# A change to a kernel

A Trainium2 kernel in raw Bass. Each change is traced through the code before it is run; then its result is given, and at the end why.

## The inputs

From the reference program:

~~~python
kernel_name = 'mk_rec_standalone_d1_rec_r8_8d88cc'
_drawn_inputs = setup_inputs
def setup_inputs(seed: int=0):
    np.random.seed(seed)
    _w = jnp.asarray
    def _rec_inputs():
        import jax
        import jax.numpy as jnp
        _rk = jax.random.key(seed)
        r_x = -0.000125008 + 0.999885 * jax.random.normal(jax.random.fold_in(_rk, 1), (2048, 32, 64), jnp.float32)
        return r_x
    r_x = _rec_inputs()
    def _L0_rec_setup():
        import jax, jax.numpy as jnp
        import numpy as np
        B, N_FEAT, D = (2048, 32, 64)
        HID1, HID2, HOF = (1024, 512, 64)
        OUT = 1
        N_PAIRS = N_FEAT * (N_FEAT - 1) // 2
        EPS = 1e-05
        def _batchnorm(h, g, beta):
            m = jnp.mean(h, axis=0)
            v = jnp.var(h, axis=0)
            return g * (h - m) * jax.lax.rsqrt(v + EPS) + beta
        _IU, _JU = np.triu_indices(N_FEAT, k=1)
        key = jax.random.key(seed)
        ks = jax.random.split(key, 16)
        s = 0.02
        return {'x': jax.random.normal(ks[0], (B, N_FEAT, D), dtype=jnp.float32), 'W1': jax.random.normal(ks[1], (N_FEAT * D, HID1), dtype=jnp.float32) * s, 'b1': jnp.zeros((HID1,), jnp.float32), 'g1': jnp.ones((HID1,), jnp.float32), 'beta1': jnp.zeros((HID1,), jnp.float32), 'W2': jax.random.normal(ks[2], (HID1, HID2), dtype=jnp.float32) * s, 'b2': jnp.zeros((HID2,), jnp.float32), 'g2': jnp.ones((HID2,), jnp.float32), 'beta2': jnp.zeros((HID2,), jnp.float32), 'W3': jax.random.normal(ks[3], (HID2, HOF), dtype=jnp.float32) * s, 'b3': jnp.zeros((HOF,), jnp.float32), 'Wc': jax.random.normal(ks[4], (HOF + N_PAIRS, OUT), dtype=jnp.float32) * s, 'bc': jnp.zeros((OUT,), jnp.float32)}
    _L0_rec_all = _L0_rec_setup()
    _L0_rec_in = {k: v for k, v in _L0_rec_all.items() if k in ('W1', 'b1', 'g1', 'beta1', 'W2', 'b2', 'g2', 'beta2', 'W3', 'b3', 'Wc', 'bc')}
    del _L0_rec_all
    return {'r_x': r_x, 'L0_rec_W1': _L0_rec_in['W1'], 'L0_rec_b1': _L0_rec_in['b1'], 'L0_rec_g1': _L0_rec_in['g1'], 'L0_rec_beta1': _L0_rec_in['beta1'], 'L0_rec_W2': _L0_rec_in['W2'], 'L0_rec_b2': _L0_rec_in['b2'], 'L0_rec_g2': _L0_rec_in['g2'], 'L0_rec_beta2': _L0_rec_in['beta2'], 'L0_rec_W3': _L0_rec_in['W3'], 'L0_rec_b3': _L0_rec_in['b3'], 'L0_rec_Wc': _L0_rec_in['Wc'], 'L0_rec_bc': _L0_rec_in['bc']}
def setup_inputs(seed=0):
    import zlib
    import numpy as np
    out = dict(_drawn_inputs(seed))
    spreads = {'L0_rec_b1': (0.0, 2.0),
     'L0_rec_g1': (1.0, 0.6),
     'L0_rec_beta1': (0.0, 2.0),
     'L0_rec_b2': (0.0, 2.0),
     'L0_rec_g2': (1.0, 0.6),
     'L0_rec_beta2': (0.0, 0.8),
     'L0_rec_b3': (0.0, 2.0)}
    factors = {'L0_rec_W1': 2.777, 'L0_rec_W2': 2.77, 'L0_rec_W3': 2.716}
    for name, (base, spread) in spreads.items():
        noise = np.random.default_rng([zlib.crc32(name.encode()), seed]).standard_normal(out[name].shape)
        drawn = base * np.exp(spread * noise) if base else spread * noise
        out[name] = jnp.asarray(drawn.astype(out[name].dtype))
    for name, factor in factors.items():
        out[name] = (out[name] * factor).astype(out[name].dtype)
    return out
~~~

## The kernel

This version passes the check below. Lines that stand in the diff are not repeated here, as marked.

~~~python
import concourse.bass as bass
from concourse import mybir
from contextlib import ExitStack
FP32 = mybir.dt.float32
FP32R = mybir.dt.float32r
ALU = mybir.AluOpType
ACT = mybir.ActivationFunctionType
AX = mybir.AxisListType
P = 128
B, NF, D = 2048, 32, 64
F = NF * D
H1, H2, HO = 1024, 512, 64
EPS = 1e-5
NT = 512
TILES = B // NT
KT = F // P
DK = P // NF
HALF = H1 // 2
MT = HALF // P
K2 = H1 // P
# ... lines 21 to 27 stand in the diff
TURNED_EARLY = KT // 2
def build(nc, x, W1, b1, g1, beta1, W2, b2, g2, beta2, W3, b3, Wc, bc, out):
    ctx = ExitStack()
    with ctx:
        def sb(name, shape, dt=FP32):
            return ctx.enter_context(nc.sbuf_tensor(name, shape, dt))
        def sem(name):
            return ctx.enter_context(nc.semaphore(name))
        w_hl = sb("w_hl", [P, KT, 2, HALF], FP32R)
        x_hl = sb("x_hl", [P, HL_SLOTS, 2, NT], FP32R)
        xT = sb("xT", [P, XT_SLOTS, NT])
        x_raw = sb("x_raw", [P, BLKS, NT])
# ... lines 40 to 64 stand in the diff
        st2 = sb("st2", [P, M2, TILES, 6])
        mv1 = sb("mv1", [P, K2, 2])
        mv2 = sb("mv2", [P, M2, 2])
        ve = sb("ve", [P, K2])
        sd = sb("sd", [P, K2])
        r0 = sb("r0", [P, K2])
        nt = sb("nt", [P, K2])
# ... lines 72 to 82 stand in the diff
        ps_par = ps_m[:, 0:NPAR]
        ps_b2 = ps_m[:, 64:64 + M2]
# ... lines 85 to 92 stand in the diff
        pool_set = sem("pool_set")
        par_turned = sem("par_turned")
        par_ready = sem("par_ready")
        c_split = sem("c_split")
        c_built = sem("c_built")
        turned = sem("turned")
        x_hi = sem("x_hi")
        x_lo = sem("x_lo")
        w_hi = sem("w_hi")
        w_lo = sem("w_lo")
        pe_steps = sem("pe_steps")
        m_done = sem("m_done")
        prod_done = sem("prod_done")
# ... lines 106 to 126 stand in the diff
        dve_chain = sem("dve_chain")
# ... lines 128 to 134 stand in the diff
            return xT[:, k % XT_SLOTS, :]
        def load_x(eng, n, quarters):
            for q in quarters:
                eng.dma_start(x_raw[32 * q:32 * q + 32, :, :],
                              x_v[n, :, :, q * NT:(q + 1) * NT]).then_inc(x_loaded, 16)
# ... lines 140 to 145 stand in the diff
        @block.sync
        def _(sp):
            def load_w1(s, k):
                if s or k >= W_STAGE:
                    sp.wait_ge(w_hi, s * KT + k - W_STAGE + 1)
                    sp.wait_ge(w_lo, s * KT + k - W_STAGE + 1)
# ... lines 152 to 175 stand in the diff
        @block.gpsimd
        def _(pool):
            pool.memset(c_raw[:, :], 0.0).then_inc(pool_set, 1)
            pool.memset(ident[:, :], 0.0).then_inc(pool_set, 1)
            pool.memset(ones[:, :], 1.0).then_inc(pool_set, 1)
# ... lines 181 to 186 stand in the diff
                    pool.wait_ge(w_hi, s * KT + k + 1)
                    if s:
                        pool.wait_ge(pe_steps, steps - KT + k + 1)
                    pool.tensor_tensor(w_hl[:, k, 1, :], w_raw[:, k % W_STAGE, :],
                                       w_hl[:, k, 0, :].bitcast(FP32), ALU.subtract).then_inc(w_lo, 1)
# ... lines 192 to 212 stand in the diff
                    act.wait_ge(pe_steps, steps - KT + k + 1)
                act.copy(w_hl[:, k, 0, :], w_raw[:, k % W_STAGE, :]).then_inc(w_hi, 1)
            def hi_of_x(s, u, k, n_next, first=False):
                act.wait_ge(turned, u * KT + k + 1)
                if not (first and k < HL_SLOTS):
                    act.wait_ge(pe_steps, u * KT + k - HL_SLOTS + 1)
                act.copy(x_hl[:, k % HL_SLOTS, 0, :], turned_slot(s, k)).then_inc(x_hi, 1)
                if k == TURNED_EARLY + 1 and n_next is not None:
                    reload_x(act, u + 1, n_next, (2, 3))
            def relu1(s, u, n):
                for m in range(MT):
                    if m < MT - 1:
                        act.wait_ge(m_done, (u - 1) * (MT - 1) + m + 1)
                    else:
# ... lines 227 to 266 stand in the diff
                    if k >= K2 // 2:
                        act.wait_ge(h1_ready, 2 * TILES * MT)
                else:
                    act.wait_ge(pe_steps2, (n - 1) * K2 + k + 1)
                act.copy(w_hl[:, K2 + k, 0, :], h1[:, k, n, :]).then_inc(h_hi, 1)
            def relu2(n):
                for m in range(M2):
                    if m < M2 - 1:
                        act.wait_ge(m2_done, n * (M2 - 1) + m + 1)
# ... lines 276 to 284 stand in the diff
            for k in range(K2 // 2, K2):
                hi_of_h1(0, k, True)
# ... lines 287 to 303 stand in the diff
            pe.wait_ge(par_loaded, 96)
            pe.transpose(ps_par, par_rows[:, :], ident[0:NPAR, 0:NPAR]).then_inc(par_turned, 1)
            def three(acc, w_hi_ap, w_lo_ap, x_hi_ap, x_lo_ap, start, stop):
                pe.matmul(acc, w_hi_ap, x_hi_ap, start=start, stop=False)
                pe.matmul(acc, w_hi_ap, x_lo_ap, start=False, stop=False)
                return pe.matmul(acc, w_lo_ap, x_hi_ap, start=False, stop=stop)
            def step1(s, u, k, first_in_sweep):
                hi, lo = x_hl[:, k % HL_SLOTS, 0, :], x_hl[:, k % HL_SLOTS, 1, :]
                pe.wait_ge(x_hi, u * KT + k + 1)
                pe.wait_ge(x_lo, u * KT + k + 1)
                if first_in_sweep:
                    pe.wait_ge(w_hi, s * KT + k + 1)
                    pe.wait_ge(w_lo, s * KT + k + 1)
                for m in range(MT):
                    if k == 0 and not (s == 0 and first_in_sweep):
                        pe.wait_ge(h1_ready, (u - 1) * MT + m + 1)
                    cols = slice(m * P, (m + 1) * P)
                    mm = three(ps[m][:, :], w_hl[:, k, 0, cols], w_hl[:, k, 1, cols], hi, lo, k == 0, k == KT - 1)
                    if k == KT - 1 and m < MT - 1:
                        mm.then_inc(m_done, 1)
                if s == 0:
                    if first_in_sweep and k == 0:
                        pe.wait_ge(c_split, 2)
                    if not (first_in_sweep and k < 2):
                        pe.wait_ge(prod_done, u * KT + k - 1)
                    mm = three(ps[4 + k % 2][:, :], c_hl[:, 0, :], c_hl[:, 1, :], hi, lo, True, True)
                mm.then_inc(pe_steps, 1)
# ... lines 331 to 342 stand in the diff
            def step2(n, k, first, m_from=0, m_to=M2):
                pe.wait_ge(h_hi, n * K2 + k + 1)
                pe.wait_ge(h_lo, n * K2 + k + 1)
                if first:
                    pe.wait_ge(w2_hi, k + 1)
                    pe.wait_ge(w2_lo, k + 1)
                for m in range(m_from, m_to):
                    if k == 0:
                        if first:
                            pe.wait_ge(h1_ready, (2 * TILES - 1) * MT + m + 1)
                        else:
                            pe.wait_ge(h2_ready, (n - 1) * M2 + m + 1)
                    cols = slice(m * P, (m + 1) * P)
                    mm = three(ps[m][:, :], w_hl[:, k, 0, cols], w_hl[:, k, 1, cols],
                               w_hl[:, K2 + k, 0, :], w_hl[:, K2 + k, 1, :], k == 0, k == K2 - 1)
                    if k == K2 - 1 and (m < M2 - 1 or m_from):
                        mm.then_inc(m2_done, 1)
                    elif m == M2 - 1 and not m_from:
# ... lines 361 to 373 stand in the diff
                    step2(n, k, False)
# ... lines 375 to 386 stand in the diff
        @block.vector
        def _(dve):
            chain = [0]
            def link(ins):
                chain[0] += 1
                ins.then_inc(dve_chain, 1)
                dve.wait_ge(dve_chain, chain[0])
# ... lines 394 to 400 stand in the diff
                dve.wait_ge(c_split, 1)
                dve.tensor_tensor(c_hl[:, 1, :], c_full[:, :, :].rearrange("p j e -> p (j e)"),
                                  c_hl[:, 0, :].bitcast(FP32), ALU.subtract).then_inc(c_split, 1)
            def turn(s, u, k, first=False, after_a=False):
                if s == 1 and k >= XT_SLOTS:
                    dve.wait_ge(x_lo, u * KT + k - XT_SLOTS + 1)
                elif not first:
                    dve.wait_ge(x_lo, (u - 1) * KT + (k + XT_SLOTS if s == 1 and not after_a else k) + 1)
                    if s == 0 or after_a:
                        dve.wait_ge(prod_done, (u - 1) * KT + k + 1)
                if k == 0:
                    dve.wait_ge(x_loaded, (u + 1) * 64)
                dve.transpose(turned_slot(s, k),
                              x_raw[:, :, :].rearrange("p b (i d) -> p b i d", d=D)[:, :, :, DK * k:DK * k + DK]
                              ).then_inc(turned, 1)
            def lo_of_x(s, u, k, first=False):
                dve.wait_ge(x_hi, u * KT + k + 1)
                if not (first and k < HL_SLOTS):
                    dve.wait_ge(pe_steps, u * KT + k - HL_SLOTS + 1)
                dve.tensor_tensor(x_hl[:, k % HL_SLOTS, 1, :], turned_slot(s, k),
# ... lines 421 to 434 stand in the diff
                dve.bn_stats(st1[:, s * MT + m, n, :], h1[:, s * MT + m, n, :]).then_inc(st1_done, 1)
            def steps_of(s, u, n, first=False, last=False):
                for k in range(KT):
                    if k < LAG and (s == 0 and not first or s == 1 and first):
                        product(n - 1, KT + k - LAG)
                    elif k >= LAG and s == 0:
                        product(n, k - LAG)
                    lo_of_x(s, u, k, first and s == 0)
                    for kk in (2 * k + 1, 2 * k + 2):
                        if kk < KT:
                            turn(s, u, kk, first and s == 0, first and s == 1)
                    if k == KT - 1 and not last:
                        turn(s, u + 1, 0)
                    if k <= LAG and (s == 0 and not first or s == 1 and first):
                        add_up(n - 1, KT + k - LAG - 1)
                    elif k >= LAG + 2 and s == 0:
                        add_up(n, k - LAG - 1)
                    if HL_SLOTS <= k < HL_SLOTS + MT:
                        if not first:
                            stats1(s, u, n - 1, k - HL_SLOTS)
                        elif s:
# ... lines 456 to 461 stand in the diff
                dve.wait_ge(sd_ready, batch + 1)
                link(dve.reciprocal(r0[:, 0:w], sd[:, 0:w]))
                link(dve.tensor_tensor(nt[:, 0:w], r0[:, 0:w], r0[:, 0:w], ALU.mult))
                link(dve.tensor_tensor(nt[:, 0:w], nt[:, 0:w], ve[:, 0:w], ALU.mult))
                link(dve.tensor_scalar(nt[:, 0:w], nt[:, 0:w], -0.5, 1.5, ALU.mult, ALU.add))
                link(dve.tensor_tensor(nt[:, 0:w], nt[:, 0:w], r0[:, 0:w], ALU.mult))
                link(dve.tensor_tensor(a[:, lo:hi], nt[:, 0:w], g[:, lo:hi], ALU.mult))
                link(dve.tensor_tensor(nt[:, 0:w], mv[:, lo:hi, 0], a[:, lo:hi], ALU.mult))
# ... lines 470 to 478 stand in the diff
                                  ALU.subtract).then_inc(h_lo, 1)
            for s in range(2):
                if s == 0:
                    turn(0, 0, 0, first=True)
                steps_of(s, s * TILES, s * TILES, first=True)
# ... lines 484 to 489 stand in the diff
                        link(dve.tensor_reduce(w3c[:, m:m + 1], w3p[:, :], AX.X, ALU.add))
# ... lines 491 to 508 stand in the diff
                stats1(1, 2 * TILES, TILES - 1, m)
            dve.wait_ge(st1_done, 2 * TILES * MT)
            for m in range(MT, K2):
                link(dve.bn_aggr(mv1[:, m, :], st1[:, m, :, :].rearrange("p t s -> p (t s)")))
            fold_scale(g1_c, be1_c, mv1, a1, c1, MT, K2, 1).then_inc(a1_ready, 1)
# ... lines 514 to 519 stand in the diff
                dve.wait_ge(h2_ready, n * M2 + m + 1)
                return dve.bn_stats(st2[:, m, n, :], h2[:, m, :, n, :])
            with dve.Fori(1, TILES) as n:
                for k in range(K2 - 1):
                    lo_of_h1(n, k)
# ... lines 525 to 544 stand in the diff
def kernel(**inputs):
    import numpy as _np
    import concourse.bacc as _bacc
    from concourse import mybir as _mybir
    from concourse.bass_utils import run_bass_kernel_spmd as _run
    nc = _bacc.Bacc("TRN2", target_bir_lowering=False, num_devices=1)
    arrays, args = {}, []
    for name in _INS:
        a = _np.ascontiguousarray(inputs[name])
        arrays[f"in_{name}_dram"] = a
        args.append(nc.dram_tensor(f"in_{name}_dram", a.shape, _mybir.dt.from_np(a.dtype), kind="ExternalInput").ap())
    for i, (shape, dtype) in enumerate(_OUTS):
        dt = _mybir.dt.from_np(_np.dtype(dtype))
        args.append(nc.dram_tensor(f"out_{i}_dram", shape, dt, kind="ExternalOutput").ap())
    build(nc, *args)
    r = _run(nc, [arrays], core_ids=[0])
    got = tuple(r.results[0][f"out_{i}_dram"] for i in range(len(_OUTS)))
    return got[0]
~~~

## The check

Each version is built for the chip and then run in the instruction-level simulator with its race detector on. The run must end, and the outputs must be finite and agree with the reference within bounds. A version can fail by a data race, a semaphore race, a deadlock, NaN or inf, wrong values, a read of memory that it has not written, or a refusal by the build. The simulator fills memory that was never written with NaN and refuses most reads of bytes that still belong to an earlier tile. The race detector takes semaphore waits and drains, with what follows from them, as order. Queue order serves between TensorE's matmuls and transposes, except in the row-tile case below; on another engine it does not order a compute instruction's write after an earlier compute instruction's read, whatever the distance. It also counts as data races, when nothing orders them, two engines on one PSUM bank and 32-partition quadrant, reads included; two matmuls from different row tiles of one tiling mode into one bank and quadrant; and two Pool instructions in which different Q7 cores both read or both write the same 16 partitions, the cores being counted from each operand's start partition. A wait on an engine's compute instruction covers its earlier compute instructions. Most reads of SBUF or PSUM bytes last written under another tensor's name are refused, padding included.

## Change 1, to the kernel above

~~~diff
--- before.py
+++ after.py
@@ -21,7 +21,7 @@
 M2 = H2 // P
 XT_SLOTS = 8
 HL_SLOTS = 4
-W_STAGE = 4
+W_STAGE = 2
 BLKS = NT // 32
 COLS = B // P
 LAG = HL_SLOTS
@@ -40,25 +40,29 @@
         h1 = sb("h1", [P, K2, TILES, NT])
         w_raw = sb("w_raw", [P, W_STAGE, HALF])
         h2 = x_raw[:, :, :].rearrange("p (m t) (q n j) -> p m (t q) n j", m=M2, n=TILES, j=32)
-        pair_sum = h1[:, K2 - 1, :, :].rearrange("p t (q n j) -> p (t q) n j", n=TILES, j=32)
-        pair_prod = h1[:, K2 - 2, :, :]
-        ident = sb("ident", [P, P])
+        sum_in = sb("sum_in", [P, BLKS, TILES, 32])
+        c1w2 = x_raw[:, 0, :]
+        w2_raw = x_raw[:, 1:1 + K2, :]
+        pair_prod = h1[:, K2 - 1, :, :]
+        setup = h1[:, K2 - 2, :, :]
+        ident = setup[:, 0, 0:P]
+        c_full = setup[:, 0, P:2 * P].rearrange("p (j e) -> p j e", e=DK)
         ones = sb("ones", [P, P])
         c_raw = sb("c_raw", [P, NF])
         c_mask = sb("c_mask", [P, DK])
-        c_full = sb("c_full", [P, NF, DK])
         c_hl = sb("c_hl", [P, 2, P], FP32R)
         NPAR = 3 * K2 + 3 * M2
-        par_rows = sb("par_rows", [NPAR, P])
+        par_rows = setup[0:NPAR, 1, 0:P]
         par = sb("par", [P, NPAR])
         b1_c, g1_c, be1_c = (par[:, i * K2:(i + 1) * K2] for i in range(3))
         b2_c, g2_c, be2_c = (par[:, 3 * K2 + i * M2:3 * K2 + (i + 1) * M2] for i in range(3))
-        w3 = sb("w3", [P, M2, HO])
-        w3p = sb("w3p", [P, HO])
-        wc_b = sb("wc_b", [P, HO])
-        b3_b = sb("b3_b", [P, HO])
+        w3 = setup[:, 2, 0:M2 * HO].rearrange("p (m h) -> p m h", m=M2)
+        w3p, wc_b, b3_b = (setup[:, 3, i * HO:(i + 1) * HO] for i in range(3))
         bc_b = sb("bc_b", [P, 1])
         w3c = sb("w3c", [P, M2])
+        gw = sb("gw", [P, M2])
+        bw = sb("bw", [P, M2])
+        warm = sb("warm", [P, 1])
         k3 = sb("k3", [P, 1])
         kc = sb("kc", [P, 1])
         st1 = sb("st1", [P, K2, TILES, 6])
@@ -72,11 +76,9 @@
         a1 = sb("a1", [P, K2])
         c1 = sb("c1", [P, K2])
         b2f = sb("b2f", [P, M2])
-        a2 = sb("a2", [P, M2])
         v2 = sb("v2", [P, M2])
         s2 = sb("s2", [P, M2])
         s2s = sb("s2s", [P, 1])
-        y_pair = sb("y_pair", [P, COLS])
         y_sb = sb("y_sb", [P, COLS])
         ps = [ctx.enter_context(nc.psum_tensor(f"ps{i}", [P, NT], FP32)) for i in range(8)]
         ps_y, ps_m = ps[6], ps[7]
@@ -85,8 +87,8 @@
         ps_k = ps_m[:, 96:97]
         x_loaded = sem("x_loaded")
         w_loaded = [sem(f"w_loaded{i}") for i in range(W_STAGE)]
-        w2b_loaded = sem("w2b_loaded")
-        c_loaded = sem("c_loaded")
+        w2_loaded = sem("w2_loaded")
+        c_loaded = [sem("c_even_loaded"), sem("c_odd_loaded")]
         par_loaded = sem("par_loaded")
         l3_loaded = sem("l3_loaded")
         y_stored = sem("y_stored")
@@ -106,21 +108,21 @@
         sum_done = sem("sum_done")
         h1_ready = sem("h1_ready")
         st1_done = sem("st1_done")
-        yp_done = sem("yp_done")
-        yp_saved = sem("yp_saved")
         ve_ready = sem("ve_ready")
         sd_ready = sem("sd_ready")
         a1_ready = sem("a1_ready")
         w2_hi = sem("w2_hi")
         w2_lo = sem("w2_lo")
+        c1w2_added = sem("c1w2_added")
         h_hi = sem("h_hi")
         h_lo = sem("h_lo")
         pe_steps2 = sem("pe_steps2")
         b2_done = sem("b2_done")
+        consts_ready = sem("consts_ready")
         b2_ready = sem("b2_ready")
         m2_done = sem("m2_done")
         h2_ready = sem("h2_ready")
-        v2_ready = sem("v2_ready")
+        h2_added = sem("h2_added")
         s2_ready = sem("s2_ready")
         y_done = sem("y_done")
         y_ready = sem("y_ready")
@@ -128,7 +130,8 @@
         x_v = x.rearrange("(n j g) i d -> n j g (i d)", n=TILES, j=32)
         w1_v = W1.rearrange("(i t e) n -> t i e n", t=KT, e=DK)
         steps = TILES * KT
-        VE = [K2 // 2, K2 // 2, M2 - 1, 1]
+        VE = [K2 // 2, K2 // 2] + [1] * M2
+        AT_W2 = list(range(TURNED_EARLY + 1, KT, 2))
         def turned_slot(s, k):
             if s == 0 and k >= XT_SLOTS:
                 return h1[:, MT + (k - XT_SLOTS) // TILES, (k - XT_SLOTS) % TILES, :]
@@ -140,6 +143,14 @@
         def reload_x(eng, u, n, quarters):
             eng.wait_ge(turned, u * KT)
             load_x(eng, n, quarters)
+        def load_c(eng, odd):
+            eng.wait_ge(pool_set, 1)
+            for i in range(odd, NF - 1, 2):
+                at = HO + i * (2 * NF - i - 1) // 2
+                src = Wc[at:at + NF - 1 - i, :].rearrange("a o -> o a").to_broadcast([DK, NF - 1 - i])
+                eng.dma_start(c_raw[DK * i:DK * i + DK, i + 1:NF], src).then_inc(c_loaded[odd], 16)
+        def flat(tile):
+            return tile.rearrange("p g n j -> p (g n j)")
         def by_rows(tile):
             return tile.rearrange("p (g j) -> p g j", j=32)
         block = ctx.enter_context(nc.Block())
@@ -152,24 +163,29 @@
                 sp.dma_start(w_raw[:, k % W_STAGE, :],
                              w1_v[k, :, :, s * HALF:(s + 1) * HALF]).then_inc(w_loaded[k % W_STAGE], 16)
             for s in range(2):
-                if s == 0:
-                    load_x(sp, 0, (0, 1))
                 for k in range(KT):
                     load_w1(s, k)
+                    if s == 0 and k == 0:
+                        load_x(sp, 0, (0, 1))
+                    if s == 0 and k == W_STAGE - 1:
+                        for i, v in enumerate((b1, g1, beta1)):
+                            sp.dma_start(par_rows[i * K2:(i + 1) * K2, :],
+                                         v.rearrange("(m p) -> m p", p=P)).then_inc(par_loaded, 16)
+                        for i, v in enumerate((b2, g2, beta2)):
+                            sp.dma_start(par_rows[3 * K2 + i * M2:3 * K2 + (i + 1) * M2, :],
+                                         v.rearrange("(m p) -> m p", p=P)).then_inc(par_loaded, 16)
                     if k == TURNED_EARLY + W_STAGE:
                         reload_x(sp, s * TILES + 1, 1, (0, 1))
                 with sp.Fori(2, TILES) as n:
                     reload_x(sp, n + s * TILES, n, (0, 1))
                 if s == 0:
+                    sp.dma_start(w3[:, :, :], W3.rearrange("(m p) h -> p m h", p=P)).then_inc(l3_loaded, 16)
+                    sp.dma_start(wc_b[:, :], Wc[0:HO, :].rearrange("a o -> o a").to_broadcast([P, HO])).then_inc(l3_loaded, 16)
+                    sp.dma_start(b3_b[:, :], b3.rearrange("(o a) -> o a", o=1).to_broadcast([P, HO])).then_inc(l3_loaded, 16)
+                    sp.dma_start(bc_b[:, :], bc.rearrange("(o a) -> o a", o=1).to_broadcast([P, 1])).then_inc(l3_loaded, 16)
                     reload_x(sp, TILES, 0, (0, 1))
-            for k in range(K2 // 2):
-                sp.wait_ge(w_hi, KT + KT - W_STAGE + k + 1)
-                sp.wait_ge(w_lo, KT + KT - W_STAGE + k + 1)
-                sp.dma_start(w_raw[:, k, :], W2[k * P:(k + 1) * P, :]).then_inc(w_loaded[k], 16)
-            sp.wait_ge(x_hi, 2 * steps)
-            sp.wait_ge(x_lo, 2 * steps)
-            sp.dma_start(xT[:, 0:K2 // 2, :],
-                         W2[H1 // 2:H1, :].rearrange("(k p) n -> p k n", p=P)).then_inc(w2b_loaded, 16)
+            sp.wait_ge(turned, 2 * steps)
+            sp.dma_start(w2_raw, W2.rearrange("(k p) n -> p k n", p=P)).then_inc(w2_loaded, 16)
             sp.wait_ge(y_ready, 1)
             sp.dma_start(out.rearrange("(p c) o -> p (c o)", c=COLS), y_sb[:, :]).then_inc(y_stored, 16)
             sp.wait_ge(y_stored, 16)
@@ -181,6 +197,7 @@
             pool.wait_ge(pool_set, 3)
             pool.affine_select(out=ident[:, :], in_=ident[:, :], compare_op=ALU.not_equal, fill=1.0, base=0,
                                pattern=[[-1, P]], channel_multiplier=1).then_inc(pool_set, 1)
+            load_c(pool, 1)
             for s in range(2):
                 for k in range(KT):
                     pool.wait_ge(w_loaded[k % W_STAGE], 16 * (s * KT // W_STAGE + k // W_STAGE + 1))
@@ -192,21 +209,9 @@
         @block.scalar
         def _(act):
             load_x(act, 0, (2, 3))
-            act.wait_ge(pool_set, 1)
-            for i in range(NF - 1):
-                at = HO + i * (2 * NF - i - 1) // 2
-                src = Wc[at:at + NF - 1 - i, :].rearrange("a o -> o a").to_broadcast([DK, NF - 1 - i])
-                act.dma_start(c_raw[DK * i:DK * i + DK, i + 1:NF], src).then_inc(c_loaded, 16)
-            for i, v in enumerate((b1, g1, beta1)):
-                act.dma_start(par_rows[i * K2:(i + 1) * K2, :],
-                              v.rearrange("(m p) -> m p", p=P)).then_inc(par_loaded, 16)
-            for i, v in enumerate((b2, g2, beta2)):
-                act.dma_start(par_rows[3 * K2 + i * M2:3 * K2 + (i + 1) * M2, :],
-                              v.rearrange("(m p) -> m p", p=P)).then_inc(par_loaded, 16)
-            act.dma_start(w3[:, :, :], W3.rearrange("(m p) h -> p m h", p=P)).then_inc(l3_loaded, 16)
-            act.dma_start(wc_b[:, :], Wc[0:HO, :].rearrange("a o -> o a").to_broadcast([P, HO])).then_inc(l3_loaded, 16)
-            act.dma_start(b3_b[:, :], b3.rearrange("(o a) -> o a", o=1).to_broadcast([P, HO])).then_inc(l3_loaded, 16)
-            act.dma_start(bc_b[:, :], bc.rearrange("(o a) -> o a", o=1).to_broadcast([P, 1])).then_inc(l3_loaded, 16)
+            load_c(act, 0)
+            act.wait_ge(pool_set, 3)
+            act.copy(warm[:, :], ones[:, 0:1])
             def hi_of_w1(s, k):
                 act.wait_ge(w_loaded[k % W_STAGE], 16 * (s * KT // W_STAGE + k // W_STAGE + 1))
                 if s:
@@ -227,40 +232,14 @@
                         act.wait_ge(pe_steps, u * KT)
                     act.activation(h1[:, s * MT + m, n, :], ps[m][:, :], ACT.Relu,
                                    bias=b1_c[:, s * MT + m:s * MT + m + 1]).then_inc(h1_ready, 1)
-            def tile1(s, u, n, n_next):
-                for k in range(KT):
-                    if k == HL_SLOTS - 1:
-                        relu1(s, u, n - 1)
-                    hi_of_x(s, u, k, n_next)
-            for s in range(2):
-                for k in range(KT):
-                    if s and k == HL_SLOTS - 1:
-                        relu1(0, TILES, TILES - 1)
-                    hi_of_w1(s, k)
-                    hi_of_x(s, s * TILES, k, 1, first=(s == 0))
-                    if s == 0 and k == 0:
-                        act.wait_ge(c_built, 1)
-                        act.copy(c_hl[:, 0, :], c_full[:, :, :].rearrange("p j e -> p (j e)")).then_inc(c_split, 1)
-                if s == 0:
-                    act.wait_ge(par_ready, 1)
-                else:
-                    act.wait_ge(yp_saved, 1)
-                with act.Fori(1, TILES - 1) as n:
-                    tile1(s, n + s * TILES, n, n + 1)
-                tile1(s, (s + 1) * TILES - 1, TILES - 1, None if s else 0)
             def root(n):
                 act.wait_ge(ve_ready, n + 1)
                 act.activation(sd[:, 0:VE[n]], ve[:, 0:VE[n]], ACT.Sqrt).then_inc(sd_ready, 1)
             def hi_of_w2(k):
                 act.wait_ge(a1_ready, 1 + k // (K2 // 2))
-                if k < K2 // 2:
-                    act.wait_ge(w_loaded[k], 16 * (2 * KT // W_STAGE + 1))
-                    act.wait_ge(pe_steps, 2 * steps - KT + K2)
-                    src = w_raw[:, k, :]
-                else:
-                    act.wait_ge(w2b_loaded, 16)
-                    src = xT[:, k - K2 // 2, :]
-                act.activation(w_hl[:, k, 0, :], src, ACT.Copy, scale=a1[:, k:k + 1]).then_inc(w2_hi, 1)
+                act.wait_ge(w2_loaded, 16)
+                act.wait_ge(pe_steps, 2 * steps - KT + k + 1)
+                act.activation(w_hl[:, k, 0, :], w2_raw[:, k, :], ACT.Copy, scale=a1[:, k:k + 1]).then_inc(w2_hi, 1)
             def hi_of_h1(n, k, first):
                 if first:
                     act.wait_ge(pe_steps, 2 * steps - KT + K2 + k + 1)
@@ -276,9 +255,31 @@
                     else:
                         act.wait_ge(pe_steps2, (n + 1) * K2)
                     act.activation(h2[:, m, :, n, :], by_rows(ps[m][:, :]), ACT.Relu, bias=b2f[:, m:m + 1]).then_inc(h2_ready, 1)
-            root(0)
-            for k in range(K2 // 2):
-                hi_of_w2(k)
+            def tile1(s, u, n, n_next):
+                for k in range(KT):
+                    if k == HL_SLOTS - 1:
+                        relu1(s, u, n - 1)
+                    hi_of_x(s, u, k, n_next)
+                    if n_next is None and k in AT_W2:
+                        hi_of_w2(AT_W2.index(k))
+            for s in range(2):
+                for k in range(KT):
+                    if s and k == HL_SLOTS - 1:
+                        relu1(0, TILES, TILES - 1)
+                    hi_of_w1(s, k)
+                    hi_of_x(s, s * TILES, k, 1, first=(s == 0))
+                    if s == 0 and k == 0:
+                        act.wait_ge(c_built, 1)
+                        act.copy(c_hl[:, 0, :], c_full[:, :, :].rearrange("p j e -> p (j e)")).then_inc(c_split, 1)
+                if s == 0:
+                    act.wait_ge(par_ready, 1)
+                else:
+                    root(0)
+                    act.wait_ge(sum_done, TILES * (KT - 1))
+                    act.wait_ge(consts_ready, 2)
+                with act.Fori(1, TILES - 1) as n:
+                    tile1(s, n + s * TILES, n, n + 1)
+                tile1(s, (s + 1) * TILES - 1, TILES - 1, None if s else 0)
             for k in range(K2 // 2):
                 hi_of_h1(0, k, True)
             relu1(1, 2 * TILES, TILES - 1)
@@ -287,17 +288,16 @@
             root(1)
             for k in range(K2 // 2, K2):
                 hi_of_w2(k)
-            act.wait_ge(b2_ready, 1)
             with act.Fori(1, TILES) as n:
                 for k in range(K2):
                     if k == K2 - 1:
+                        act.wait_ge(b2_ready, 1)
                         relu2(n - 1)
                     hi_of_h1(n, k, False)
             for m in range(M2):
                 act.wait_ge(m2_done, (TILES - 1) * (M2 - 1) + m + 1)
                 act.activation(h2[:, m, :, TILES - 1, :], by_rows(ps[m][:, :]), ACT.Relu, bias=b2f[:, m:m + 1]).then_inc(h2_ready, 1)
-                if m >= M2 - 2:
-                    root(m - M2 + 4)
+                root(2 + m)
         @block.tensor
         def _(pe):
             pe.wait_ge(pool_set, 4)
@@ -331,12 +331,6 @@
             for s in range(2):
                 for k in range(KT):
                     step1(s, s * TILES, k, True)
-                    if s and k == 7:
-                        pe.wait_ge(sum_done, TILES * (KT - 1))
-                        for c in range(COLS):
-                            mm = pe.matmul(ps_y[:, c:c + 1], pair_sum[:, c, :, :].rearrange("p n j -> p (n j)"),
-                                           ones[:, 0:1], start=True, stop=True)
-                        mm.then_inc(yp_done, 1)
                 with pe.Fori(1, TILES) as n:
                     for k in range(KT):
                         step1(s, n + s * TILES, k, False)
@@ -361,13 +355,11 @@
                         mm.then_inc(pe_steps2, 1)
             for k in range(K2):
                 step2(0, k, True)
-                if k == K2 // 2:
-                    pe.wait_ge(a1_ready, 2)
+                if k == K2 - 2:
+                    pe.wait_ge(c1w2_added, K2)
                     for m in range(M2):
-                        for kk in range(K2):
-                            w = w_raw[:, kk, m * P:(m + 1) * P] if kk < K2 // 2 else \
-                                xT[:, kk - K2 // 2, m * P:(m + 1) * P]
-                            mm = pe.matmul(ps_b2[:, m:m + 1], w, c1[:, kk:kk + 1], start=(kk == 0), stop=(kk == K2 - 1))
+                        mm = pe.matmul(ps_b2[:, m:m + 1], c1w2[:, m * P:(m + 1) * P], ones[:, 0:1],
+                                       start=True, stop=True)
                     mm.then_inc(b2_done, 1)
             with pe.Fori(1, TILES - 1) as n:
                 for k in range(K2):
@@ -375,12 +367,11 @@
             for m in range(M2):
                 for k in range(K2):
                     step2(TILES - 1, k, False, m, m + 1)
-            pe.wait_ge(yp_saved, 1)
-            for m in range(M2):
-                pe.wait_ge(v2_ready, 1 if m < M2 - 1 else 2)
-                for c in range(COLS):
-                    mm = pe.matmul(ps_y[:, c:c + 1], h2[:, m, c, :, :].rearrange("p n j -> p (n j)"), v2[:, m:m + 1],
-                                   start=(m == 0 and c == 0), stop=(m == M2 - 1), skip_group_check=True)
+            for c in range(COLS):
+                if c % 4 == 0:
+                    pe.wait_ge(h2_added, M2 + c // 4)
+                mm = pe.matmul(ps_y[:, c:c + 1], sum_in[:, c, :, :].rearrange("p n j -> p (n j)"), ones[:, 0:1],
+                               start=True, stop=True)
             mm.then_inc(y_done, 1)
             pe.wait_ge(s2_ready, 1)
             pe.matmul(ps_k, ones[:, :], s2s[:, :], start=True, stop=True).then_inc(y_done, 1)
@@ -394,7 +385,8 @@
             def build_c():
                 dve.wait_ge(pool_set, 4)
                 link(dve.tensor_reduce(c_mask[:, :], ident[:, :].rearrange("p (i e) -> p e i", e=DK), AX.X, ALU.max))
-                dve.wait_ge(c_loaded, 16 * (NF - 1))
+                dve.wait_ge(c_loaded[0], 16 * (NF // 2))
+                dve.wait_ge(c_loaded[1], 16 * (NF // 2 - 1))
                 for e in range(DK):
                     last = dve.tensor_scalar(c_full[:, :, e], c_raw[:, :], c_mask[:, e:e + 1], None, ALU.mult)
                 last.then_inc(c_built, 1)
@@ -421,14 +413,14 @@
                                   x_hl[:, k % HL_SLOTS, 0, :].bitcast(FP32), ALU.subtract).then_inc(x_lo, 1)
             def product(n, k):
                 dve.wait_ge(pe_steps, n * KT + k + 1)
-                dst = pair_sum[:, :, n, :] if k == 0 else by_rows(pair_prod[:, k % 4, :])
+                dst = sum_in[:, :, n, :] if k == 0 else by_rows(pair_prod[:, k % 4, :])
                 dve.tensor_tensor(dst, by_rows(ps[4 + k % 2][:, :]), by_rows(turned_slot(0, k)),
                                   ALU.mult).then_inc(prod_done, 1)
             def add_up(n, k):
                 dve.wait_ge(prod_done, n * KT + k + 1)
                 if k >= 2:
                     dve.wait_ge(sum_done, n * (KT - 1) + k - 1)
-                dve.tensor_tensor(pair_sum[:, :, n, :], pair_sum[:, :, n, :], by_rows(pair_prod[:, k % 4, :]),
+                dve.tensor_tensor(sum_in[:, :, n, :], sum_in[:, :, n, :], by_rows(pair_prod[:, k % 4, :]),
                                   ALU.add).then_inc(sum_done, 1)
             def stats1(s, u, n, m):
                 dve.wait_ge(h1_ready, (u - 1) * MT + m + 1)
@@ -456,6 +448,9 @@
                             stats1(s - 1, u, TILES - 1, k - HL_SLOTS)
                     if first and s == 0 and k == 0:
                         build_c()
+                    if last and k in AT_W2:
+                        lo_of_w2(AT_W2.index(k))
+                        add_c1w2(AT_W2.index(k))
             def fold_scale(g, be, mv, a, c, lo, hi, batch):
                 w = hi - lo
                 dve.tensor_scalar(ve[:, 0:w], mv[:, lo:hi, 1], EPS, None, ALU.add).then_inc(ve_ready, 1)
@@ -470,9 +465,15 @@
                 return dve.tensor_tensor(c[:, lo:hi], be[:, lo:hi], nt[:, 0:w], ALU.subtract)
             def lo_of_w2(k):
                 dve.wait_ge(w2_hi, k + 1)
-                src = w_raw[:, k, :] if k < K2 // 2 else xT[:, k - K2 // 2, :]
-                dve.scalar_tensor_tensor(w_hl[:, k, 1, :], src, a1[:, k:k + 1], w_hl[:, k, 0, :].bitcast(FP32),
-                                         ALU.mult, ALU.subtract).then_inc(w2_lo, 1)
+                dve.scalar_tensor_tensor(w_hl[:, k, 1, :], w2_raw[:, k, :], a1[:, k:k + 1],
+                                         w_hl[:, k, 0, :].bitcast(FP32), ALU.mult, ALU.subtract).then_inc(w2_lo, 1)
+            def add_c1w2(k):
+                if k == 0:
+                    ins = dve.tensor_scalar(c1w2, w2_raw[:, 0, :], c1[:, 0:1], None, ALU.mult)
+                else:
+                    dve.wait_ge(c1w2_added, k)
+                    ins = dve.scalar_tensor_tensor(c1w2, w2_raw[:, k, :], c1[:, k:k + 1], c1w2, ALU.mult, ALU.add)
+                ins.then_inc(c1w2_added, 1)
             def lo_of_h1(n, k):
                 dve.wait_ge(h_hi, n * K2 + k + 1)
                 dve.tensor_tensor(w_hl[:, K2 + k, 1, :], h1[:, k, n, :], w_hl[:, K2 + k, 0, :].bitcast(FP32),
@@ -484,6 +485,11 @@
                 if s == 0:
                     dve.wait_ge(par_turned, 1)
                     dve.tensor_copy(par[:, :], ps_par).then_inc(par_ready, 1)
+                else:
+                    dve.wait_ge(st1_done, TILES * MT)
+                    for m in range(MT):
+                        link(dve.bn_aggr(mv1[:, m, :], st1[:, m, :, :].rearrange("p t s -> p (t s)")))
+                    fold_scale(g1_c, be1_c, mv1, a1, c1, 0, MT, 0).then_inc(a1_ready, 1)
                     dve.wait_ge(l3_loaded, 64)
                     for m in range(M2):
                         link(dve.tensor_tensor(w3p[:, :], w3[:, m, :], wc_b[:, :], ALU.mult))
@@ -491,18 +497,11 @@
                     link(dve.tensor_tensor(w3p[:, :], b3_b[:, :], wc_b[:, :], ALU.mult))
                     link(dve.tensor_reduce(k3[:, :], w3p[:, :], AX.X, ALU.add))
                     link(dve.tensor_tensor(k3[:, :], k3[:, :], bc_b[:, :], ALU.add))
-                else:
-                    dve.wait_ge(yp_done, 1)
-                    dve.tensor_copy(y_pair[:, :], ps_y[:, 0:COLS]).then_inc(yp_saved, 1)
+                    dve.tensor_tensor(gw[:, :], g2_c, w3c[:, :], ALU.mult).then_inc(consts_ready, 1)
+                    dve.tensor_tensor(bw[:, :], be2_c, w3c[:, :], ALU.mult).then_inc(consts_ready, 1)
                 with dve.Fori(1, TILES - s) as n:
                     steps_of(s, n + s * TILES, n)
             steps_of(1, 2 * TILES - 1, TILES - 1, last=True)
-            dve.wait_ge(st1_done, TILES * MT)
-            for m in range(MT):
-                link(dve.bn_aggr(mv1[:, m, :], st1[:, m, :, :].rearrange("p t s -> p (t s)")))
-            fold_scale(g1_c, be1_c, mv1, a1, c1, 0, MT, 0).then_inc(a1_ready, 1)
-            for k in range(K2 // 2):
-                lo_of_w2(k)
             for k in range(K2 // 2):
                 lo_of_h1(0, k)
             for m in range(MT):
@@ -514,6 +513,8 @@
             for k in range(K2 // 2, K2):
                 lo_of_w2(k)
                 lo_of_h1(0, k)
+            for k in range(K2 // 2, K2):
+                add_c1w2(k)
             dve.wait_ge(b2_done, 1)
             dve.tensor_tensor(b2f[:, :], ps_b2, b2_c, ALU.add).then_inc(b2_ready, 1)
             def stats2(n, m):
@@ -525,20 +526,29 @@
                 for m in range(M2):
                     stats2(n - 1, m)
                 lo_of_h1(n, K2 - 1)
-            def norm2(lo, hi, batch):
-                for m in range(lo, hi):
-                    link(stats2(TILES - 1, m))
-                    link(dve.bn_aggr(mv2[:, m, :], st2[:, m, :, :].rearrange("p t s -> p (t s)")))
-                link(fold_scale(g2_c, be2_c, mv2, a2, s2, lo, hi, batch))
-                dve.tensor_tensor(v2[:, lo:hi], a2[:, lo:hi], w3c[:, lo:hi], ALU.mult).then_inc(v2_ready, 1)
-                link(dve.tensor_tensor(s2[:, lo:hi], s2[:, lo:hi], w3c[:, lo:hi], ALU.mult))
-            norm2(0, M2 - 1, 2)
-            norm2(M2 - 1, M2, 3)
+            dve.wait_ge(consts_ready, 2)
+            for m in range(M2):
+                link(stats2(TILES - 1, m))
+                link(dve.bn_aggr(mv2[:, m, :], st2[:, m, :, :].rearrange("p t s -> p (t s)")))
+                dve.tensor_scalar(ve[:, 0:1], mv2[:, m, 1:2], EPS, None, ALU.add).then_inc(ve_ready, 1)
+                dve.wait_ge(sd_ready, 3 + m)
+                link(dve.reciprocal(r0[:, 0:1], sd[:, 0:1]))
+                link(dve.tensor_scalar(nt[:, 0:1], r0[:, 0:1], r0[:, 0:1], ve[:, 0:1], ALU.mult, ALU.mult))
+                link(dve.tensor_scalar(nt[:, 0:1], nt[:, 0:1], -0.5, 1.5, ALU.mult, ALU.add))
+                link(dve.tensor_scalar(v2[:, m:m + 1], nt[:, 0:1], r0[:, 0:1], gw[:, m:m + 1], ALU.mult, ALU.mult))
+                pieces = 1 if m < M2 - 1 else 4
+                for i in range(pieces):
+                    at = slice(i * BLKS // pieces, (i + 1) * BLKS // pieces)
+                    if m and not i:
+                        dve.wait_ge(h2_added, m)
+                    dve.scalar_tensor_tensor(flat(sum_in[:, at, :, :]), flat(h2[:, m, at, :, :]), v2[:, m:m + 1],
+                                             flat(sum_in[:, at, :, :]), ALU.mult, ALU.add).then_inc(h2_added, 1)
+                link(dve.tensor_scalar(s2[:, m:m + 1], mv2[:, m, 0:1], v2[:, m:m + 1], bw[:, m:m + 1],
+                                       ALU.mult, ALU.subtract))
             dve.tensor_reduce(s2s[:, :], s2[:, :], AX.X, ALU.add).then_inc(s2_ready, 1)
             dve.wait_ge(y_done, 2)
-            link(dve.tensor_tensor(kc[:, :], k3[:, :], ps_k, ALU.add))
-            dve.scalar_tensor_tensor(y_sb[:, :], ps_y[:, 0:COLS], kc[:, 0:1], y_pair[:, :], ALU.add,
-                                     ALU.add).then_inc(y_ready, 1)
+            link(dve.tensor_tensor(kc[:, :], k3[:, :], ps_k, ALU.subtract))
+            dve.tensor_scalar(y_sb[:, :], ps_y[:, 0:COLS], kc[:, 0:1], None, ALU.add).then_inc(y_ready, 1)
 _INS = ['r_x', 'L0_rec_W1', 'L0_rec_b1', 'L0_rec_g1', 'L0_rec_beta1', 'L0_rec_W2', 'L0_rec_b2', 'L0_rec_g2',
         'L0_rec_beta2', 'L0_rec_W3', 'L0_rec_b3', 'L0_rec_Wc', 'L0_rec_bc']
 _OUTS = [((B, 1), 'float32')]
~~~

### Trace

1. Hunks in order.
   - `W_STAGE` 4→2.
   - `sum_in` is new; `ident`, `c_full`, `par_rows`, `w3`, `w3p`, `wc_b`, `b3_b` become views of `h1[:, 6]`; `pair_prod` moves to `h1[:, 7]`; `c1w2` and `w2_raw` become views of `x_raw`; `gw`, `bw`, `warm` are added; `a2` and `y_pair` go.
   - Semaphores: `w2_loaded`, split `c_loaded`, `c1w2_added`, `consts_ready`, `h2_added`; `VE` has six entries, `AT_W2` is new.
   - SP: par and layer-3 loads move here; W2 is one DMA.
   - Pool: odd rows of `c_raw`.
   - ACT: `hi_of_w2` runs inside the last tile; `root(0)` moves earlier; `relu2` waits `b2_ready`.
   - PE: `ps_b2` from `c1w2`; `ps_y` from `sum_in`; the mid-sweep `ps_y` group goes.
   - DVE: first fold moved, `add_c1w2`, new layer-2 tail.

2. Space, since growth meets a tight total. Large: `w_hl` 65536, `x_hl` 16384, `xT` 16384, `x_raw` 32768, `h1` 65536, `w_raw` 4096, `sum_in` 8192: 208896 bytes. Small, rounded up to 32: `ones` 512, `c_raw` 128, `c_mask` 32, `c_hl` 1024, `par` 160, seven tiny ones 224, `st1` 768, `st2` 384, `mv1`/`mv2` 96, four temporaries 128, `a1`/`c1` 64, `b2f`/`v2`/`s2` 96, `s2s` 32, `y_sb` 64: 3712. Total 212608. The Trainium skill's SBUF page gives about 208 KiB usable, 212992. It fits by a few hundred bytes.

3. `W_STAGE = 2`. Thresholds `16 * (s * KT // W_STAGE + k // W_STAGE + 1)`: s=0 k=0 gives 16, k=15 gives 128, s=1 k=0 gives 144. Eight loads per slot per sweep match. SP reloads x at k=10, after `load_w1(0, 10)`, which needs `w_hi` and `w_lo` 9. It then waits `turned` 16. DVE turns slots 2k+1 and 2k+2 at step k, so slot 15 is turned at k=7, needing only weights 0..7. No cycle.

4. Does anything overwrite `h1[:, 6]` too early? Turned slots are blocks `MT + (k-8)//4`, so 4 and 5. `relu1(1, ...)` writes block 6 at m=2, from the second sweep's loop on. Before that loop ACT does `act.wait_ge(consts_ready, 2)`. DVE raises it after every `w3p`, `b3_b` and `k3` link, and after its `ident` and `c_full` reads. PE's read of `ident` and `par_rows` precedes `par_turned`, which DVE awaited. ACT's own `c_full` read is ordered through `c_split`, since DVE waits for it in `build_c`. All these views are under the name `h1`, so the names agree.

5. `pair_prod` and turned blocks 4, 5 against `relu1(1, ...)`: ACT waits `sum_done, TILES * (KT - 1)` = 60. DVE makes 15 adds a tile, the last at k=4 of the second sweep's first tile. Each add waits for its product, so all readers are done.

6. Start-up loads. `par_loaded` gets 6 × 16 = 96, the printed wait. `load_c`: even i gives 16 DMAs, odd i 15; DVE waits 256 and 240. Both issuers wait `pool_set` 1, the `c_raw` memset. `l3_loaded` gets 64, issued before SP's sweep ends, so DVE's wait in sweep two is met.

7. Moved first fold. `st1_done` must be 16: loop tiles 1..3 of sweep 0 give 12, the first tile of sweep 1 gives 4. DVE then raises `ve_ready` 1; ACT, past its own first tile, runs `root(0)`. DVE's `steps_of` needs x of tile 5, which SP (k=10) and ACT (k=9) load without waiting on the fold. It closes.

8. W2 into `x_raw`. SP waits `turned, 2 * steps` = 128, reached at DVE's k=7 in the last tile (u=7). `AT_W2` is 9, 11, 13, 15, four entries for k=0..3. `hi_of_w2(0)` waits `a1_ready` 1, `w2_loaded` 16, `pe_steps` 113: step 0 of the last tile has read `w_hl[:, 0]`. DVE waits `w2_hi` before overwriting the low half, so it inherits PE's order. PE needs neither until `step2(0, 0)`, after all 128 steps of layer 1, so no deadlock.

9. Could `add_c1w2(0)` overwrite `x_raw[:, 0, :]` under DVE's own earlier transposes, which queue order does not cover? `lo_of_w2(0)` waits `w2_hi`, ACT waited `w2_loaded`, SP waited `turned` 128. That chain orders it. `c1` is covered because ACT waited `a1_ready`, raised by the instruction that writes `c1`.

10. `ps_b2`. DVE raises `c1w2_added` to 4 in the last tile and to 8 after `lo_of_h1(0, 7)`, which needs `h_hi` 8 only; ACT raises that without PE's step2. PE waits 8 after `step2(0, 6)`, then multiplies `c1w2` columns by `ones`: the partition sum of c1·W2, as before. DVE's `b2_done` wait orders its PSUM read.

11. `relu2(0)` writes `h2`, over `w2_raw` and `c1w2`. Is ACT's own read in `hi_of_w2` ordered? ACT waits `b2_ready`; DVE had waited `w2_hi` 8 and `b2_done` by then. ACT reaches this at k=7 of n=1, after `hi_of_h1(1, 6)` needing `pe_steps2` 7, which PE raises before its `c1w2_added` wait. Every reader is covered.

12. Layer-2 tail. `ve_ready` goes to 3+m, `root(2 + m)` waits 3+m, DVE waits `sd_ready` 3+m. `v2 = nt*r0*gw` is the normal scale times the folded W3. All pointer scalars are fp32 in SBUF, legal on VectorE. `h2_added`: 1, 2, 3, then 4..7 from the four pieces; PE waits 4 + c//4, so 4..7, each covering four of 16 blocks. In-place adds wait `h2_added` m before the next pass.

13. Values. `sum_in[:, c]` flattens (n j), the order x and `h2` share; its sum over partitions adds pair products and h2·v2. `s2 = mean*v2 - bw`, and `kc = k3 - ps_k` restores the sign. `ps_y` is now written once only, each column with `start=True` and a single matmul, so bits cleared in the bank lose no partial sum.

14. The remaining doubt is the margin of a few hundred bytes, an allocator detail. The riskiest new access is `relu2(0)` writing `h2` over `w2_raw` and `c1w2`, closed by `act.wait_ge(b2_ready, 1)`. No fault was found; a pass is expected.

Verdict before the run: it passes the check (chance of passing: 84 in 100).

### Result

The version passed the check.

## Why change 1 passed

A near version deadlocked:

~~~text
DeadlockException: Deadlock detected!
simulate(): machine quiescent with 17 timeline(s) still parked — deadlock:
  core 0 I-2151: parked on SemWait { wait: SyncWait { sync_type: semaphore, id: 115, ant_name: Some("x_hi"), wait_mode: sem_ge_reg, wait_value: None, wait_reg: Some("PE_tmp_2148") }, receive_overhead_ns: 12 }
  core 0 I-3545: parked on SemWait { wait: SyncWait { sync_type: semaphore, id: 107, ant_name: Some("l3_loaded"), wait_mode: sem_ge_imm, wait_value: Some(64), wait_reg: None }, receive_overhead_ns: 7 }
[cut]
~~~

From that version to this one:

~~~diff
--- before.py
+++ after.py
@@ -180,10 +180,9 @@
                     reload_x(sp, n + s * TILES, n, (0, 1))
                 if s == 0:
-                    reload_x(sp, TILES, 0, (0, 1))
-                else:
                     sp.dma_start(w3[:, :, :], W3.rearrange("(m p) h -> p m h", p=P)).then_inc(l3_loaded, 16)
                     sp.dma_start(wc_b[:, :], Wc[0:HO, :].rearrange("a o -> o a").to_broadcast([P, HO])).then_inc(l3_loaded, 16)
                     sp.dma_start(b3_b[:, :], b3.rearrange("(o a) -> o a", o=1).to_broadcast([P, HO])).then_inc(l3_loaded, 16)
                     sp.dma_start(bc_b[:, :], bc.rearrange("(o a) -> o a", o=1).to_broadcast([P, 1])).then_inc(l3_loaded, 16)
+                    reload_x(sp, TILES, 0, (0, 1))
             sp.wait_ge(turned, 2 * steps)
             sp.dma_start(w2_raw, W2.rearrange("(k p) n -> p k n", p=P)).then_inc(w2_loaded, 16)
~~~

The place most easily broken is DVE's moved `dve.wait_ge(l3_loaded, 64)`, an unchanged line that stood in the s=0 branch before. It now stands in the `else` (s=1) branch, between the first tile of sweep 1 and the loop over the rest. By then DVE has turned five tiles plus slot 0 of the next: `turned` is 5 × 16 + 1 = 81.

In the near version SP issued the `w3`, `wc_b`, `b3_b` and `bc_b` loads in its own s=1 branch, after `with sp.Fori(2, TILES) as n: reload_x(sp, n + s * TILES, n, (0, 1))`. With n=2 and s=1 that waits `turned` 6 × 16 = 96. SP's queue needs DVE to go past 81 and DVE needs SP's loads: a cycle. The message names `l3_loaded` at 64, which is DVE's wait. The PE entry on `x_hi` likely follows, because ACT is held by `act.wait_ge(consts_ready, 2)`, which DVE raises only after those loads. SP's own entry is cut.

In this version the four loads come under `if s == 0:`, before `reload_x(sp, TILES, 0, (0, 1))`. The reloads ahead of them wait only for `turned` 16, 32 and 48, which DVE reaches in sweep 0. The rule comes from the code and message: an engine issues nothing behind an unmet wait on its queue.

The trace in hindsight. The forecast was right. Step 6 decided it: "`l3_loaded` gets 64, issued before SP's sweep ends". The placement is right, though the step does not count SP's `turned` waits ahead of the loads: 16, 32, 48, all below the 81 at which DVE waits.

The recounted figures hold: 212608 bytes with a few hundred spare, `turned` 128, `pe_steps` 113, `c1w2_added` 8, `h2_added` 4 to 7.

The pass settles the space margin of step 14 for this build and the simulated ordering of `relu2(0)` over `w2_raw`. A chip run is not run.

To carry over. When a wait on loaded data moves to another place in an engine's order, list every wait that precedes the load on the issuing queue and check with counts that each is met before the consumer blocks.
